# A change to a kernel

A Trainium2 kernel in Tile for eight cores. Each change is traced through the code before it is run; then its result is given, and at the end why.

## The inputs

From the reference program:

~~~python
kernel_name = 'mk_decoder_postln_d1_seqx_r8_197fe4'
~~~

The reference program's inputs, by name, type and shape, before any split over the cores:

~~~text
x: bfloat16 [16, 56, 256]
ctx_1024: bfloat16 [16, 1500, 128]
L0_attn_Wq: bfloat16 [16, 256, 16]
L0_attn_bq: bfloat16 [16, 16]
L0_attn_Wk: bfloat16 [16, 256, 16]
L0_attn_bk: bfloat16 [16, 16]
L0_attn_Wv: bfloat16 [16, 256, 16]
L0_attn_bv: bfloat16 [16, 16]
L0_attn_Wo: bfloat16 [256, 256]
L0_attn_bo: bfloat16 [256]
L0_xattn_Wq: bfloat16 [256, 2048]
L0_xattn_Wk: bfloat16 [128, 2048]
L0_xattn_Wv: bfloat16 [128, 2048]
L0_xattn_Wo: bfloat16 [2048, 256]
L0_xattn_gq: bfloat16 [128]
L0_xattn_gk: bfloat16 [128]
L0_ffn_proj1: bfloat16 [1024, 256]
L0_ffn_proj1_bias: bfloat16 [1024]
L0_ffn_proj2: bfloat16 [256, 1024]
L0_ffn_proj2_bias: bfloat16 [256]
L0_ffn_gate_w: bfloat16 [256, 8]
~~~

## The kernel

This version passes the check below.

~~~python
import ml_dtypes
import numpy as np
import concourse.bass as bass
import concourse.tile as tile
from concourse import mybir
F32 = mybir.dt.float32
BF16 = mybir.dt.bfloat16
AF = mybir.ActivationFunctionType
OP = mybir.AluOpType
AX = mybir.AxisListType
H = 16
Q = 56
KV = 1500
NB = 2
NEG = -3.0e38
ROWS = ("core_a", "core_b", "hbm")
GROUP = [list(range(8))]
def input_shard_spec():
    return {
        "x": (ROWS, None, None),
        "ctx_1024": (ROWS, None, None),
    }
def tables():
    p = np.arange(128)
    ident = np.eye(128)
    causal = np.where((np.arange(64)[None, :] <= (p % 64)[:, None]) & (np.arange(64)[None, :] < Q), 0.0, NEG)
    quad = ((p // 16) % 4)[:, None] == np.arange(4)[None, :]
    half = (p // 64)[:, None] == np.arange(2)[None, :]
    return np.concatenate([ident, causal, quad, half], axis=1).astype(ml_dtypes.bfloat16)
class Psum:
    def __init__(self, make, pool):
        self.make, self.pool, self.tile, self.users, self.slot = make, pool, None, 0, None
    def __call__(self):
        if self.tile is None:
            self.tile = self.make()
        return self.tile
class Plan:
    HOP, SLACK, SELF, EPS = 0.19, 0.3, 0.09, 0.06
    def __init__(self, slots, start):
        self.ops, self.slots, self.start = [], {k: [start] * n for k, n in slots.items()}, start
    def op(self, alts, fn=None, after=(), use=(), pri=0.0, at=0.0):
        if isinstance(alts, tuple):
            alts = [(alts[0], alts[1], fn)]
        for u in use:
            u.users += 1
        o = dict(alts=alts, after=[a for a in after if a is not None and a["end"] is None], use=list(use), pri=(pri, len(self.ops)), at=at)
        o.update(end=None, eng=None, left=0, kids=[])
        self.ops.append(o)
        return o
    def keep_warm(self, out):
        last, more = None, []
        for c in out:
            if c[3]["eng"] == "pe":
                if last is not None and any(a <= last < b for a, b in self.windows):
                    n = int((c[0] - last - 0.1) / 0.06)
                    if n > 0:
                        more.append((last + 0.001, -1, lambda n=n: self.filler(n), c[3]))
                last = c[3]["end"]
        return sorted(out + more, key=lambda c: c[:2])
    def run(self):
        free = {e: self.start for e in ("pe", "act", "dve", "pool")}
        ready, out, backlog = [], [], self.start
        for o in self.ops:
            o["left"] = len(o["after"])
            for a in o["after"]:
                a["kids"].append(o)
        def settle(o, eng, end):
            o["eng"], o["end"] = eng, end
            for u in o["use"]:
                u.users -= 1
                u.last = max(getattr(u, "last", 0.0), end)
                if u.users == 0 and u.slot is not None:
                    self.slots[u.pool].append(u.last + self.SLACK)
            for k in o["kids"]:
                k["left"] -= 1
                if k["left"] == 0:
                    admit(k)
        def admit(o):
            if callable(o["alts"]):
                o["alts"] = o["alts"]()
            if not o["alts"]:
                last = max(o["after"], key=lambda a: a["end"])
                settle(o, last["eng"], last["end"])
            else:
                ready.append(o)
        for o in [o for o in self.ops if o["left"] == 0]:
            admit(o)
        while ready:
            best = {}
            for o in ready:
                need = {}
                for u in o["use"]:
                    if u.slot is None:
                        need[u.pool] = need.get(u.pool, 0) + 1
                slot_at = o["at"]
                for p, n in need.items():
                    times = sorted(self.slots[p])
                    slot_at = max(slot_at, times[n - 1]) if len(times) >= n else float("inf")
                for alt in o["alts"]:
                    e = alt[0]
                    t = max(slot_at, free[e])
                    for a in o["after"]:
                        t = max(t, a["end"] + (self.SELF if a["eng"] == e and e != "pe" else 0.0 if a["eng"] == e else self.HOP if o["pri"][0] < 0 else self.SLACK))
                    if len(alt) > 3:
                        t = max(t, backlog - alt[3])
                    best.setdefault(e, []).append((t, o["pri"], alt, o))
            e = min(best, key=lambda e: min(c[0] for c in best[e]))
            t0 = min(c[0] for c in best[e])
            assert t0 < float("inf"), "no slot"
            t, _, alt, o = min((c for c in best[e] if c[0] <= t0 + self.EPS), key=lambda c: c[1])
            ready.remove(o)
            cost = alt[1] * (1.6 if e == "pe" and t < 12.0 else 1.0)
            for u in o["use"]:
                if u.slot is None:
                    times = sorted(self.slots[u.pool])
                    u.slot = times.pop(0)
                    self.slots[u.pool] = times
            free[e] = t + cost
            if len(alt) > 3:
                backlog = max(backlog, t + cost) + 1.09
            out.append((t, len(out), alt[2], o))
            o["t"] = t
            settle(o, e, t + cost)
        assert all(o["end"] is not None for o in self.ops), "unreached operations"
        out.sort(key=lambda c: c[:2])
        out = self.keep_warm(out)
        for c in out:
            c[2]()
        self.end = max(free.values(), default=0.0)
def mm(*cols):
    return sum(max(0.022, c / 2350.0) for c in cols)
def t_act(n, psum=True, ptr=0):
    return 0.000833 * n + (0.051 if psum else 0.093) + 0.093 * ptr
def t_dve(n, rate=1.04):
    return 0.00104 / 1.04 * rate * n + 0.07
def kernel(tc: tile.TileContext, ins: dict, outs: list) -> None:
    nc = tc.nc
    ins = {k: v[tuple(slice(None) for _ in v.shape)] for k, v in ins.items()}
    out = outs[0][:, :, :]
    pe, act, dve, pool, sp = nc.tensor, nc.scalar, nc.vector, nc.gpsimd, nc.sync
    tab_d = nc.inline_tensor(tables())
    with (
        nc.allow_low_precision(reason="bf16 operands, fp32 sums"),
        tc.sbuf_pool(name="w", bufs=1) as W,
        tc.sbuf_pool(name="work", bufs=2) as S,
        tc.psum_pool(name="kp", bufs=5) as KP,
        tc.psum_pool(name="av", bufs=2) as AV,
        tc.psum_pool(name="ss", bufs=1) as SSP,
    ):
        P = Plan({"kp": 5, "av": 2}, 8.8)
        def wt(name, shape, dt=BF16):
            return W.tile(shape, dt, name=name)
        def kp(name, shape, dt=F32, pool="kp"):
            pl = {"kp": KP, "av": AV}[pool]
            return Psum(lambda: pl.tile(shape, dt, name=name, tag=pool), pool)
        def st(name, shape, dt, bufs):
            box = []
            def get():
                if not box:
                    box.append(S.tile(shape, dt, name=name, tag=name, bufs=bufs))
                return box[0]
            return get
        tab = wt("tab", [128, 198])
        ctxn = wt("ctxn", [128, NB, 12, 130])
        wk = wt("wk", [128, H * 128])
        wv = wt("wv", [128, H * 128])
        wq = wt("wq", [128, 2, H * 128])
        wo = wt("wo", [128, H, 256])
        p1n = wt("p1n", [128, 8, 256])
        p2n = wt("p2n", [128, 2, 1024])
        sq_w = wt("sq_w", [128, H, 2, 16])
        sk_w = wt("sk_w", [128, H, 2, 16])
        sv_w = wt("sv_w", [128, H, 2, 16])
        so_w = wt("so_w", [128, 2, 256])
        x_in = wt("x_in", [128, 256])
        names = ("L0_attn_bq", "L0_attn_bk", "L0_attn_bv", "L0_attn_bo", "L0_xattn_gq", "L0_xattn_gk",
                 "L0_ffn_proj1_bias", "L0_ffn_proj2_bias")
        sizes = (256, 256, 256, 256, 128, 128, 1024, 256)
        row = {n: wt("r_" + n, [1, s]) for n, s in zip(names, sizes)}
        idle = wt("idle", [128, 512])
        ones = wt("ones", [128, 128])
        cx = [ins["ctx_1024"][b].rearrange("(p t) c -> p t c", t=12) for b in range(NB)]
        def ld_ctx(eng, b, k):
            eng.dma_start(ctxn[0:125, b, 4 * k : 4 * k + 4, 0:128], cx[b][:, 4 * k : 4 * k + 4, :])
        so_d = {w: ins[nm].rearrange("h (p j) d -> p h j d", j=2) for w, nm in (
            ("q", "L0_attn_Wq"), ("k", "L0_attn_Wk"), ("v", "L0_attn_Wv"))}
        wq_d = ins["L0_xattn_Wq"].rearrange("(c p) n -> p c n", p=128)
        def ld_row(eng, nm):
            n = ins[nm]
            n = n.rearrange("h d -> (h d)") if len(n.shape) == 2 else n
            eng.dma_start(row[nm][:], n.rearrange("(o e) -> o e", o=1))
        with tc.manual_schedule():
            dve.memset(x_in[:], 0.0)
            dve.memset(ones[:], 1.0)
            dve.memset(idle[:], 0.0)
            act.dma_start(x_in[0:Q, :], ins["x"][0])
            sp.dma_start(tab[:], tab_d[:, :])
            act.dma_start(x_in[64 : 64 + Q, :], ins["x"][1])
            sp.dma_start(sq_w[:], so_d["q"])
            act.dma_start(sk_w[:], so_d["k"])
            ld_row(sp, "L0_attn_bq")
            ld_row(act, "L0_attn_bk")
            sp.dma_start(wk[:, 0:1024], ins["L0_xattn_Wk"][:, 0:1024])
            ld_ctx(act, 0, 0)
            act.preload_act_table_set("natural_log_exp_and_others")
            sp.dma_start(sv_w[:], so_d["v"])
            sp.dma_start(wk[:, 1024:2048], ins["L0_xattn_Wk"][:, 1024:2048])
            for nm in names[2:]:
                ld_row(pool, nm)
            ld_ctx(sp, 0, 1)
            sp.dma_start(so_w[:], ins["L0_attn_Wo"].rearrange("(c p) e -> p c e", p=128))
            ld_ctx(sp, 0, 2)
            for k in range(2):
                sp.dma_start(wq[:, :, 1024 * k : 1024 * k + 1024], wq_d[:, :, 1024 * k : 1024 * k + 1024])
            for k in range(3):
                ld_ctx(sp, 1, k)
            sp.dma_start(wv[:], ins["L0_xattn_Wv"])
            sp.dma_start(wo[:], ins["L0_xattn_Wo"].rearrange("(h p) e -> p h e", p=128))
            sp.dma_start(p1n[:], ins["L0_ffn_proj1"].rearrange("(j p) e -> p j e", p=128))
            sp.dma_start(p2n[:], ins["L0_ffn_proj2"].rearrange("(c p) n -> p c n", p=128))
        AT = dict(x=11.9, tab=11.4, sq=12.9, sk=13.8, wk0=14.6, ctx00=15.4, sv=16.2, wk1=17.0, ctx01=17.7, so=18.1,
                  ctx02=18.8, wq0=20.4, wq1=22.0, ctx10=22.7, ctx11=23.4, ctx12=24.1, wv=25.6, wo=29.0, p1=30.6,
                  p2=32.2, bias=15.0)
        ident = tab[:, 0:128]
        causal = tab[:, 128:192]
        quad = tab[:, 192:196]
        half = tab[:, 196:198]
        epsk = wt("epsk", [128, 1], F32)
        dve.memset(epsk[:], 128.0e-5)
        eps1 = wt("eps1", [128, 1], F32)
        dve.memset(eps1[:], 1.0e-5)
        pool.memset(ctxn[:, :, :, 128:130], 1.0)
        ctxT = wt("ctxT", [128, 6, 504])
        pool.memset(ctxT[:, :, 500:504], 0.0)
        x2 = wt("x2", [128, 256])
        dve.memset(x2[:], 0.0)
        def rsqrt_op(dst, src, bias, n, scale=1.0, **kw):
            def go():
                tmp = S.tile([128, n], F32, name="ln_tmp", tag="ln_tmp")
                act.activation(tmp[:], src(), AF.Ln, bias=bias, scale=scale)
                act.activation(dst(), tmp[:], AF.Exp, scale=-0.5)
            return P.op(("act", 2 * t_act(n) + 0.1), go, **kw)
        def copy_op(dst, src, n, bf16, **kw):
            return P.op(
                [
                    ("dve", t_dve(n, 0.52 if bf16 else 1.04), lambda: dve.tensor_copy(dst(), src())),
                    ("act", t_act(n), lambda: act.copy(dst(), src())),
                ],
                **kw,
            )
        def layernorm_ops(r, dst, p0, n, after, use, pri):
            sl = slice(p0, p0 + n)
            stt = st("st", [128, 6], F32, 3)
            mv = st("mv", [128, 2], F32, 3)
            lt = st("lt", [128, 1], F32, 3)
            rstd = st("rstd", [128, 1], F32, 3)
            def stats():
                dve.bn_stats(stt()[sl], r())
                dve.bn_aggr(mv()[sl], stt()[sl])
            def root():
                act.activation(lt()[sl], mv()[sl, 1:2], AF.Ln, bias=eps1[sl])
                act.activation(rstd()[sl], lt()[sl], AF.Exp, scale=-0.5)
            a = P.op(("dve", 0.48), stats, after=after, use=use, pri=pri)
            a = P.op(("act", 0.42), root, after=[a], pri=pri)
            return P.op(
                ("dve", 0.45),
                lambda: dve.tensor_scalar(dst, r(), mv()[sl, 0:1], rstd()[sl], op0=OP.subtract, op1=OP.mult),
                after=[a],
                use=use,
                pri=pri,
            )
        warm = kp("warm", [128, 512], pool="av")
        def warm_up():
            for _ in range(6):
                pe.matmul(warm()[:], lhsT=ones[:], rhs=idle[:], start=True, stop=True)
        P.op(("pe", 2.4), warm_up, use=[warm], pri=-20, at=9.2)
        X = -10.0
        tp = kp("tp", [128, 2, 128], BF16)
        def x_transpose():
            for c in range(2):
                pe.transpose(tp()[:, c, :], x_in[:].rearrange("t (p j) -> t j p", j=2)[:, c, :], ident)
        a_tp = P.op(("pe", mm(128, 128)), x_transpose, use=[tp], pri=X, at=max(AT["x"], AT["tab"]))
        xT = wt("xT", [128, 2, 128])
        a_xT = P.op(("dve", 0.2), lambda: dve.tensor_copy(xT[:], tp()[:]), after=[a_tp], use=[tp], pri=X)
        xT2 = wt("xT2", [128, 2, NB, 2, 64])
        a_xT2 = P.op(
            ("pool", 1.1),
            lambda: pool.tensor_copy(
                xT2[:].rearrange("p c b r k -> p (c b) r k"),
                xT[:].rearrange("p c (b k) -> p (c b) k", b=NB).unsqueeze(2).to_broadcast([128, 4, 2, 64]),
            ),
            after=[a_xT],
            pri=X,
        )
        s_ps = [kp(f"s_ps{u}", [128, 8, 64], pool="av") for u in range(2)]
        def masked(u):
            pe.matmul(
                s_ps[u]()[:],
                lhsT=ident,
                rhs=causal.unsqueeze(1).to_broadcast([128, 8, 64]),
                start=True,
                stop=False,
                skip_group_check=True,
            )
        a_mask = [
            P.op(("pe", mm(512)), lambda u=u: masked(u), use=[s_ps[u]], pri=X, at=AT["tab"]) for u in range(2)
        ]
        qkw = [wt(f"qkw{i}", [128, 2, H, 16]) for i in range(2)]
        a_w = []
        for i, (raw, key) in enumerate(((sq_w, "sq"), (sk_w, "sk"))):
            src, dst = raw[:].rearrange("p h j d -> p j h d"), qkw[i]
            a_w.append(
                P.op(
                    [
                        ("dve", 0.2, lambda s=src, d=dst: dve.tensor_copy(d[:], s)),
                        ("act", 0.52, lambda s=src, d=dst: act.copy(d[:], s)),
                    ],
                    pri=X,
                    at=AT[key],
                )
            )
        qk_ps = [kp(f"qk_ps{i}", [128, 2, 128]) for i in range(2)]
        def project(i):
            for m in range(2):
                for c in range(2):
                    pe.matmul(
                        qk_ps[i]()[:, m, :],
                        lhsT=qkw[i][:, c, 8 * m : 8 * m + 8, :],
                        rhs=xT[:, c, :],
                        start=(c == 0),
                        stop=False,
                    )
                pe.matmul(
                    qk_ps[i]()[:, m, :],
                    lhsT=row[("L0_attn_bq", "L0_attn_bk")[i]][:, 128 * m : 128 * m + 128],
                    rhs=ones[0:1, :],
                    start=False,
                    stop=True,
                )
        a_qk = [
            P.op(("pe", mm(*[128] * 6)), lambda i=i: project(i), after=[a_xT, a_w[i]], use=[qk_ps[i]], pri=X)
            for i in range(2)
        ]
        qT = wt("qT", [128, 2, 128])
        a_qT = P.op(
            ("act", t_act(256)),
            lambda: act.activation(qT[:], qk_ps[0]()[:], AF.Copy, scale=0.25),
            after=[a_qk[0]],
            use=[qk_ps[0]],
            pri=X,
        )
        kbd = wt("kbd", [128, 2, NB, 4, 64])
        a_kbd = [
            P.op(
                ("dve", t_dve(512)),
                lambda m=m: dve.tensor_mul(
                    kbd[:, m],
                    qk_ps[1]()[:, m, :].rearrange("p (b k) -> p b k", b=NB).unsqueeze(2).to_broadcast([128, NB, 4, 64]),
                    quad.unsqueeze(1).unsqueeze(3).to_broadcast([128, NB, 4, 64]),
                ),
                after=[a_qk[1]],
                use=[qk_ps[1]],
                pri=X,
            )
            for m in range(2)
        ]
        mx = [wt(f"mx{u}", [128, 8], F32) for u in range(2)]
        s_sb = [wt(f"s_sb{u}", [128, 8, 64], F32) for u in range(2)]
        prob = [wt(f"prob{u}", [128, 8, 64]) for u in range(2)]
        pT = [wt(f"pT{u}", [128, 4, 128]) for u in range(2)]
        vbd = wt("vbd", [128, NB, 8, 34])
        y_ps = kp("y_ps", [128, 8, 34])
        def scores(u):
            for m in range(2):
                for b in range(NB):
                    pe.matmul(
                        s_ps[u]()[64 * b : 64 * b + 64, 4 * m : 4 * m + 4, :],
                        lhsT=qT[64 * u : 64 * u + 64, m, 64 * b : 64 * b + 64],
                        rhs=kbd[64 * u : 64 * u + 64, m, b],
                        start=False,
                        stop=True,
                        skip_group_check=True,
                    )
        def prob_t(u, ps):
            for g in range(4):
                pe.transpose(ps()[:, g, :], prob[u][:, 2 * g : 2 * g + 2, :], ident)
        def weigh(u):
            for g in range(4):
                pair = 4 * (g // 2) + 2 * u + g % 2
                for b in range(NB):
                    pe.matmul(
                        y_ps()[64 * b : 64 * b + 64, pair, :],
                        lhsT=pT[u][:, g, 64 * b : 64 * b + 64],
                        rhs=vbd[:, b, pair, :],
                        start=True,
                        stop=True,
                    )
        a_pT = []
        for u in range(2):
            a = P.op(("pe", 0.6), lambda u=u: scores(u), after=[a_qT, *a_kbd, a_mask[u]], use=[s_ps[u]], pri=X)
            a = P.op(
                ("dve", t_dve(512)),
                lambda u=u: dve.tensor_reduce(mx[u][:], s_ps[u]()[:], axis=AX.X, op=OP.max),
                after=[a],
                use=[s_ps[u]],
                pri=X,
            )
            a = P.op(
                ("dve", t_dve(512)),
                lambda u=u: dve.tensor_sub(s_sb[u][:], s_ps[u]()[:], mx[u][:].unsqueeze(2).to_broadcast([128, 8, 64])),
                after=[a],
                use=[s_ps[u]],
                pri=X,
            )
            a = P.op(
                ("act", t_act(512, False)),
                lambda u=u: act.activation(prob[u][:], s_sb[u][:], AF.Exp),
                after=[a],
                pri=X,
            )
            pt = kp(f"pt_ps{u}", [128, 4, 128], BF16)
            a = P.op(("pe", mm(*[128] * 4)), lambda u=u, pt=pt: prob_t(u, pt), after=[a], use=[pt], pri=X)
            a_pT.append(
                copy_op(lambda u=u: pT[u][:], lambda pt=pt: pt()[:], 512, True, after=[a], use=[pt], pri=X)
            )
        v_ps = kp("v_ps", [128, NB, 256])
        def project_v():
            for b in range(NB):
                for c in range(2):
                    pe.matmul(
                        v_ps()[:, b, :],
                        lhsT=xT2[:, c, b].rearrange("p r k -> p (r k)"),
                        rhs=sv_w[:, :, c, :],
                        start=(c == 0),
                        stop=False,
                    )
                pe.matmul(v_ps()[:, b, :], lhsT=ones[0:1, :], rhs=row["L0_attn_bv"][:], start=False, stop=True)
        def spread_v():
            dve.tensor_mul(
                vbd[:, :, :, 0:32].rearrange("p b g (r d) -> p (b g) r d", r=2),
                v_ps()[:].rearrange("p b (g r d) -> p (b g) r d", g=8, r=2),
                half.unsqueeze(1).unsqueeze(3).to_broadcast([128, 16, 2, 16]),
            )
        a_half = P.op(
            ("pool", 0.15),
            lambda: pool.tensor_copy(
                vbd[:, :, :, 32:34].rearrange("p b g r -> p (b g) r"), half.unsqueeze(1).to_broadcast([128, 16, 2])
            ),
            at=AT["tab"],
        )
        a = P.op(("pe", mm(*[256] * 6)), project_v, after=[a_xT2], use=[v_ps], pri=X, at=max(AT["sv"], AT["bias"]))
        a_vbd = P.op(("dve", t_dve(512)), spread_v, after=[a, a_half], use=[v_ps], pri=X)
        a_y = [
            P.op(("pe", mm(*[34] * 8)), lambda u=u: weigh(u), after=[a_pT[u], a_vbd], use=[y_ps], pri=X)
            for u in range(2)
        ]
        rs = wt("rs", [128, 8, 2], F32)
        y = wt("y", [128, 8, 2, 16])
        def mean():
            dve.reciprocal(rs[:], y_ps()[:, :, 32:34])
            dve.tensor_mul(
                y[:],
                y_ps()[:, :, 0:32].rearrange("p g (r d) -> p g r d", r=2),
                rs[:].unsqueeze(3).to_broadcast([128, 8, 2, 16]),
            )
        a = P.op(("dve", 0.6), mean, after=a_y, use=[y_ps], pri=X)
        yt_ps = kp("yt_ps", [128, 2, 128], BF16)
        def y_transpose():
            for m in range(2):
                pe.transpose(yt_ps()[:, m, :], y[:, 4 * m : 4 * m + 4], ident)
        a = P.op(("pe", mm(128, 128)), y_transpose, after=[a], use=[yt_ps], pri=X)
        yT = wt("yT", [128, 2, 128])
        a_yT = P.op(("dve", 0.2), lambda: dve.tensor_copy(yT[:], yt_ps()[:]), after=[a], use=[yt_ps], pri=X)
        o_ps = kp("o_ps", [128, 256])
        def project_o(part):
            if part == 0:
                pe.matmul(o_ps()[:], lhsT=ident, rhs=x_in[:], start=True, stop=False)
                pe.matmul(o_ps()[:], lhsT=ones[0:1, :], rhs=row["L0_attn_bo"][:], start=False, stop=False)
            else:
                for m in range(2):
                    pe.matmul(o_ps()[:], lhsT=yT[:, m, :], rhs=so_w[:, m, :], start=False, stop=(m == 1))
        a = P.op(("pe", mm(256, 256)), lambda: project_o(0), after=a_y, use=[o_ps], pri=X, at=AT["bias"])
        a = P.op(("pe", mm(256, 256)), lambda: project_o(1), after=[a, a_yT], use=[o_ps], pri=X)
        x1 = wt("x1", [128, 256])
        a_x1 = layernorm_ops(lambda: o_ps()[:], x1[:], 0, 128, [a], [o_ps], X)
        x1t_ps = kp("x1t_ps", [128, 2, 128], BF16)
        def x1_transpose():
            for c in range(2):
                pe.transpose(x1t_ps()[:, c, :], x1[:, 128 * c : 128 * c + 128], ident)
        a = P.op(("pe", mm(128, 128)), x1_transpose, after=[a_x1], use=[x1t_ps], pri=X)
        x1T = wt("x1T", [128, 2, 128])
        a_x1T = P.op(("dve", 0.2), lambda: dve.tensor_copy(x1T[:], x1t_ps()[:]), after=[a], use=[x1t_ps], pri=X)
        g2r = wt("g2r", [1, 128], F32)
        g2 = wt("g2", [128, 1], F32)
        one32 = wt("one32", [1, 1], F32)
        dve.memset(one32[:], 1.0)
        g2_ps = kp("g2_ps", [128, 1])
        flag = wt("flag", [1, 1], mybir.dt.int32)
        gmax = wt("gmax", [1, 1], F32)
        def bound():
            dve.tensor_reduce(gmax[:], g2r[:], axis=AX.X, op=OP.max, apply_absolute_value=True)
            dve.tensor_scalar(flag[:], gmax[:], 5.0, None, op0=OP.is_gt)
        wkT = wt("wkT", [128, H, 128])
        a = P.op(
            ("dve", 0.2),
            lambda: dve.tensor_mul(g2r[:], row["L0_xattn_gq"][:], row["L0_xattn_gk"][:]),
            at=16.0,
        )
        a = P.op(
            ("pe", 0.1),
            lambda: pe.matmul(g2_ps()[:], lhsT=g2r[:], rhs=one32[:], start=True, stop=True),
            after=[a],
            use=[g2_ps],
        )
        P.op(("dve", 0.3), bound, after=[a], pri=50.0, at=40.0)
        a_g2 = P.op(("dve", 0.07), lambda: dve.tensor_copy(g2[:], g2_ps()[:]), after=[a], use=[g2_ps])
        def wk_transpose(g, ps):
            for i in range(8):
                h = 8 * g + i
                pe.transpose(ps()[:, i, :], wk[:, 128 * h : 128 * h + 128], ident)
        a_wkT = []
        for g in range(2):
            ps = kp("t_ps", [128, 8, 128], BF16)
            a = P.op(("pe", mm(*[128] * 8)), lambda g=g, ps=ps: wk_transpose(g, ps), use=[ps], pri=2.0, at=20.0, after=[a_g2])
            dst = wkT[:, 8 * g : 8 * g + 8, :].rearrange("p a b -> p (a b)")
            a_wkT.append(
                P.op(
                    [
                        ("dve", 0.65, lambda d=dst, ps=ps: dve.tensor_scalar(
                            d, ps()[:].rearrange("p a b -> p (a b)"), g2[:], None, op0=OP.mult)),
                        ("act", 1.0, lambda d=dst, ps=ps: act.activation(
                            d, ps()[:].rearrange("p a b -> p (a b)"), AF.Copy, scale=g2[:])),
                    ],
                    after=[a],
                    use=[ps],
                    pri=2.0,
                )
            )
        qp = wt("qp", [128, NB, H, Q])
        def queries(b, g, pri):
            q_ps = kp("q_ps", [128, 8, Q])
            qs = st("qs", [128, 8, Q], BF16, 3)
            qr = st("qr", [128, 8, Q], BF16, 3)
            rq = st("rq", [128, 8 * Q], F32, 3)
            m_ps = kp("m_ps", [128, 8 * Q])
            qp_ps = kp("qp_ps", [128, 8, Q])
            def proj():
                for i in range(8):
                    h = 8 * g + i
                    for c in range(2):
                        pe.matmul(
                            q_ps()[:, i, :],
                            lhsT=wq[:, c, 128 * h : 128 * h + 128],
                            rhs=x1T[:, c, 64 * b : 64 * b + Q],
                            start=(c == 0),
                            stop=(c == 1),
                        )
            def fold():
                for i in range(8):
                    pe.matmul(qp_ps()[:, i], lhsT=wkT[:, 8 * g + i, :], rhs=qr()[:, i, :], start=True, stop=True)
            a0 = P.op(("pe", mm(*[56] * 16)), proj, after=[a_x1T], use=[q_ps], pri=pri, at=AT["wq1"])
            a = P.op(("act", t_act(448)), lambda: act.activation(qs()[:], q_ps()[:], AF.Square), after=[a0], use=[q_ps], pri=pri)
            a1 = P.op(("dve", t_dve(448)), lambda: dve.tensor_copy(qr()[:], q_ps()[:]), after=[a0], use=[q_ps], pri=pri)
            a = P.op(
                ("pe", mm(448)),
                lambda: pe.matmul(m_ps()[:], lhsT=ones[:], rhs=qs()[:].rearrange("p a b -> p (a b)"), start=True, stop=True),
                after=[a],
                use=[m_ps],
                pri=pri,
            )
            a = rsqrt_op(
                lambda: rq()[:], lambda: m_ps()[:], eps1[:], 8 * Q, scale=1.0 / 128, after=[a], use=[m_ps], pri=pri
            )
            a1 = P.op(("pe", mm(*[56] * 8)), fold, after=[a1, a_wkT[g]], use=[qp_ps], pri=pri)
            return P.op(
                ("dve", t_dve(448)),
                lambda: dve.tensor_mul(
                    qp[:, b, 8 * g : 8 * g + 8, :].rearrange("p a b -> p (a b)"),
                    qp_ps()[:].rearrange("p a b -> p (a b)"),
                    rq()[:],
                ),
                after=[a, a1],
                use=[qp_ps],
                pri=pri,
            )
        a_qp = {(b, g): queries(b, g, X + 1 if b == 0 else 1.5) for b in range(NB) for g in range(2)}
        def ctx_transpose(blk, pri):
            b, k = divmod(blk, 3)
            ps = kp("c_ps", [128, 4, 128], BF16)
            def go():
                for i in range(4):
                    pe.transpose(ps()[:, i, 0:125], ctxn[0:125, b, 4 * k + i, 0:128], ident[0:125, 0:125])
            a = P.op(("pe", mm(*[128] * 4)), go, use=[ps], pri=pri, at=AT[f"ctx{b}{k}"])
            dst = ctxT[:, blk, 0:500].rearrange("p (t k) -> p t k", t=4)
            return copy_op(lambda: dst, lambda: ps()[:, :, 0:125], 500, True, after=[a], use=[ps], pri=pri)
        p1T = wt("p1T", [128, 2, 1024])
        p2T = wt("p2T", [128, 8, 256])
        a_ffn = []
        def ffn_weights(c, pri):
            ps1, ps2 = kp("t_ps", [128, 8, 128], BF16), kp("t_ps", [128, 8, 128], BF16)
            def go(ps, which):
                for j in range(8):
                    src = p1n[:, j, 128 * c : 128 * c + 128] if which == 0 else p2n[:, c, 128 * j : 128 * j + 128]
                    pe.transpose(ps()[:, j, :], src, ident)
            a = P.op(("pe", mm(*[128] * 8)), lambda: go(ps1, 0), use=[ps1], pri=pri, at=AT["p1"])
            a_ffn.append(copy_op(lambda: p1T[:, c, :], lambda: ps1()[:].rearrange("p a b -> p (a b)"), 1024, True, after=[a], use=[ps1], pri=pri))
            a = P.op(("pe", mm(*[128] * 8)), lambda: go(ps2, 1), use=[ps2], pri=pri, at=AT["p2"])
            a_ffn.append(copy_op(lambda: p2T[:, :, 128 * c : 128 * c + 128], lambda: ps2()[:], 1024, True, after=[a], use=[ps2], pri=pri))
        ss_all = SSP.tile([128, 512], F32, name="ss_all")
        ss_ps = ss_all[:, 0:384].rearrange("p (a t h) -> p a t h", a=6, t=4)
        rk = wt("rk", [128, 6, 4, H], F32)
        final = wt("final", [128, 256])
        def norms(blk, pri):
            a_ct = ctx_transpose(blk, pri - 0.5)
            done = []
            for h in range(H):
                ps = kp("k_ps", [128, 512])
                sq = st("sq", [128, 504], BF16, 14)
                kc = st("kc", [128, 504], BF16, 5)
                pick = {}
                def proj(h=h, ps=ps):
                    pe.matmul(
                        ps()[:, 0:503],
                        lhsT=wk[:, 128 * h : 128 * h + 128],
                        rhs=ctxT[:, blk, 0:503],
                        start=True,
                        stop=True,
                    )
                def by_act(ps=ps, sq=sq):
                    act.activation(sq()[:, 0:503], ps()[:, 0:503], AF.Square)
                def by_dve(ps=ps, kc=kc):
                    dve.tensor_copy(kc()[:, 0:503], ps()[:, 0:503])
                def by_pool(sq=sq, kc=kc):
                    pool.tensor_mul(sq()[:, 0:503], kc()[:, 0:503], kc()[:, 0:503])
                def reduce(h=h, sq=sq):
                    for t in range(4):
                        pe.matmul(
                            ss_ps[:, blk, t, h : h + 1],
                            lhsT=sq()[:, 125 * t : 125 * t + 128],
                            rhs=ones[:, 0:1],
                            start=True,
                            stop=True,
                        )
                a = P.op(("pe", mm(503)), proj, after=[a_ct], use=[ps], pri=pri, at=AT["wk0" if h < 8 else "wk1"])
                e = P.op([("act", t_act(503), by_act), ("dve", t_dve(503), by_dve, 1.5)], after=[a], use=[ps], pri=pri)
                a = P.op(lambda e=e, f=by_pool: [("pool", 1.09, f)] if e["eng"] == "dve" else [], after=[e], pri=pri)
                done.append(P.op(("pe", 0.085), reduce, after=[a], pri=pri - 0.2))
            return rsqrt_op(
                lambda: rk[:, blk].rearrange("p a b -> p (a b)"),
                lambda: ss_ps[:, blk].rearrange("p a b -> p (a b)"),
                epsk[:],
                64,
                after=done,
                pri=pri - 0.3,
            )
        def weighted(b, av, tt, pr):
            for i in range(7):
                w_ = pr()[0:125, 128 * i : 128 * i + 128]
                if i < 6:
                    parts = [(av[i // 3], 129 * (i % 3), 0, 129)]
                else:
                    parts = [(av[0], 387, 0, 125), (av[1], 387, 125, 129)]
                for a_, at, lo, hi in parts:
                    pe.matmul(
                        a_()[:, at : at + hi - lo],
                        lhsT=w_,
                        rhs=ctxn[0:125, b, tt, lo:hi],
                        start=(tt == 0 and i % 3 == 0 and i < 6),
                        stop=(tt == 11),
                        skip_group_check=True,
                    )
        def attend(blk, av, a_rk, last, pri):
            b = blk // 3
            for t in range(4):
                tt = 4 * (blk % 3) + t
                sc = st("sc", [128, H, Q], F32, 3)
                pr = st("pr", [128, H * Q], BF16, 5)
                both = []
                for g in range(2):
                    ps = kp("st_ps", [128, 8, Q])
                    def score(g=g, t=t, ps=ps):
                        pe.matmul(
                            ps()[:],
                            lhsT=ctxT[:, blk, 125 * t : 125 * t + 128],
                            rhs=qp[:, b, 8 * g : 8 * g + 8, :],
                            start=True,
                            stop=True,
                        )
                    def scale(g=g, t=t, ps=ps, sc=sc):
                        dve.tensor_mul(
                            sc()[:, 8 * g : 8 * g + 8],
                            ps()[:],
                            rk[:, blk, t, 8 * g : 8 * g + 8].unsqueeze(2).to_broadcast([128, 8, Q]),
                        )
                    a = P.op(("pe", mm(448)), score, after=[a_rk, a_qp[b, g]], use=[ps], pri=pri)
                    both.append(P.op(("dve", t_dve(448)), scale, after=[a], use=[ps], pri=pri))
                a = P.op(
                    ("act", t_act(896, False)),
                    lambda sc=sc, pr=pr: act.activation(pr()[:], sc()[:].rearrange("p a b -> p (a b)"), AF.Exp),
                    after=both,
                    pri=pri,
                )
                last = P.op(("pe", mm(*[129] * 7) + 0.01), lambda tt=tt, pr=pr: weighted(b, av, tt, pr), after=[a, last], use=av, pri=pri)
            return last
        def attend_shifted(b, av):
            def scaled(tt):
                blk, t = 3 * b + tt // 4, tt % 4
                sc = S.tile([128, H, Q], F32, name="sc", tag="sc", bufs=3)
                for g in range(2):
                    ps = KP.tile([128, 8, Q], F32, name="sf_ps", tag="kp")
                    pe.matmul(
                        ps[:],
                        lhsT=ctxT[:, blk, 125 * t : 125 * t + 128],
                        rhs=qp[:, b, 8 * g : 8 * g + 8, :],
                        start=True,
                        stop=True,
                    )
                    dve.tensor_mul(
                        sc[:, 8 * g : 8 * g + 8],
                        ps[:],
                        rk[:, blk, t, 8 * g : 8 * g + 8].unsqueeze(2).to_broadcast([128, 8, Q]),
                    )
                return sc[:].rearrange("p a b -> p (a b)")
            top = wt(f"top{b}", [128, H * Q], F32)
            dve.memset(top[:], -3.0e38)
            for tt in range(12):
                sc = scaled(tt)
                dve.tensor_max(top[0:125], top[0:125], sc[0:125])
            topb = S.tile([128, H * Q], BF16, name="topb", tag="topb", bufs=1)
            dve.tensor_copy(topb[:], top[:])
            tt_ps = KP.tile([128, 7, 128], BF16, name="tt_ps", tag="kp")
            for i in range(7):
                pe.transpose(tt_ps[:, i, :], topb[:, 128 * i : 128 * i + 128], ident)
            m32 = S.tile([128, 7], F32, name="m32", tag="m32", bufs=1)
            dve.tensor_reduce(m32[:], tt_ps[:], axis=AX.X, op=OP.max)
            mrep = S.tile([128, 7, 128], BF16, name="mrep", tag="mrep", bufs=1)
            dve.tensor_copy(mrep[:], m32[:].unsqueeze(2).to_broadcast([128, 7, 128]))
            for i in range(7):
                mb_ps = KP.tile([128, 128], F32, name="mb_ps", tag="kp")
                pe.matmul(mb_ps[:], lhsT=mrep[:, i, :], rhs=ident, start=True, stop=True)
                dve.tensor_copy(top[:, 128 * i : 128 * i + 128], mb_ps[:])
            for tt in range(12):
                sc = scaled(tt)
                dve.tensor_sub(sc, sc, top[:])
                pr = S.tile([128, H * Q], BF16, name="pr", tag="pr", bufs=5)
                act.activation(pr[:], sc, AF.Exp)
                weighted(b, av, tt, lambda pr=pr: pr)
        PARTS = ((0, 6), (6, 11), (11, 16))
        def values(b, av, last, pri):
            p0 = 64 * b
            rows_ = slice(p0, p0 + Q)
            an = st("an", [128, 7, 128], BF16, 2)
            rd = st("rd", [128, 7], F32, 2)
            aT = st("aT", [128, H * Q], BF16, 2)
            oT = st("oT", [128, H, Q], BF16, 2)
            def v(k):
                return av[k]()[:, 0:387].rearrange("p (n c) -> p n c", c=129)
            def recip():
                for k in range(2):
                    dve.reciprocal(rd()[:, 3 * k : 3 * k + 3], v(k)[:, :, 128])
                dve.reciprocal(rd()[:, 6:7], av[1]()[:, 390:391])
            def norm(k):
                dve.tensor_mul(
                    an()[:, 3 * k : 3 * k + 3, :],
                    v(k)[:, :, 0:128],
                    rd()[:, 3 * k : 3 * k + 3].unsqueeze(2).to_broadcast([128, 3, 128]),
                )
            def norm6():
                dve.tensor_scalar(an()[:, 6, 0:125], av[0]()[:, 387:512], rd()[:, 6:7], None, op0=OP.mult)
            def norm1():
                for i in range(3, 6):
                    act.activation(an()[:, i, :], v(1)[:, i - 3, 0:128], AF.Copy, scale=rd()[:, i : i + 1])
                act.activation(an()[:, 6, 125:128], av[1]()[:, 387:390], AF.Copy, scale=rd()[:, 6:7])
            a_r = P.op(("dve", 0.25), recip, after=[last], use=av, pri=pri)
            n0 = P.op(("dve", t_dve(384)), lambda: norm(0), after=[a_r], use=av, pri=pri)
            n6 = P.op(("dve", t_dve(125) + 0.1), norm6, after=[a_r], use=av, pri=pri)
            n1 = P.op(("act", 0.9), norm1, after=[a_r], use=av, pri=pri)
            at_ps = [kp("at_ps", [128, 3, 128], BF16), kp("at_ps", [128, 4, 128], BF16)]
            def trans(k):
                for i in range(3 + k):
                    pe.transpose(at_ps[k]()[:, i, :], an()[:, 3 * k + i, :], ident)
            a0 = P.op(("pe", mm(*[128] * 3)), lambda: trans(0), after=[n0], use=[at_ps[0]], pri=pri)
            a1 = P.op(("pe", mm(*[128] * 4)), lambda: trans(1), after=[n1, n6], use=[at_ps[1]], pri=pri)
            a0 = copy_op(lambda: aT()[:, 0:384], lambda: at_ps[0]()[:].rearrange("p a b -> p (a b)"), 384, True, after=[a0], use=[at_ps[0]], pri=pri)
            a1 = copy_op(lambda: aT()[:, 384:896], lambda: at_ps[1]()[:].rearrange("p a b -> p (a b)"), 512, True, after=[a1], use=[at_ps[1]], pri=pri)
            a_o = []
            for lo, hi in PARTS:
                ps = kp("ot_ps", [128, hi - lo, Q])
                def head(lo=lo, hi=hi, ps=ps):
                    for h in range(lo, hi):
                        pe.matmul(
                            ps()[:, h - lo, :],
                            lhsT=wv[:, 128 * h : 128 * h + 128],
                            rhs=aT()[:, Q * h : Q * h + Q],
                            start=True,
                            stop=True,
                        )
                a = P.op(("pe", mm(*[64] * (hi - lo))), head, after=[a0] + ([a1] if hi > 6 else []), use=[ps], pri=pri, at=AT["wv"])
                a_o.append(copy_op(lambda lo=lo, hi=hi: oT()[:, lo:hi], lambda ps=ps: ps()[:], Q * (hi - lo), False, after=[a], use=[ps], pri=pri))
            xt = kp("xot_ps", [128, 2, Q])
            xo = kp("xo_ps", [128, 256])
            xoT = st("xoT", [128, 2, Q], BF16, 2)
            def resid():
                pe.matmul(xo()[rows_], lhsT=ident[:, p0 : p0 + Q], rhs=x1[:], start=True, stop=False, skip_group_check=True)
            def out_proj(lo, hi):
                for h in range(lo, hi):
                    for c in range(2):
                        pe.matmul(
                            xt()[:, c, :],
                            lhsT=wo[:, h, 128 * c : 128 * c + 128],
                            rhs=oT()[:, h, :],
                            start=(h == 0 and c == 0),
                            stop=(h == 15),
                            skip_group_check=True,
                        )
            def back():
                for c in range(2):
                    pe.matmul(
                        xo()[rows_, 128 * c : 128 * c + 128],
                        lhsT=xoT()[:, c, :],
                        rhs=ident,
                        start=False,
                        stop=True,
                        skip_group_check=True,
                    )
            a = None
            for (lo, hi), o_ in zip(PARTS, a_o):
                a = P.op(("pe", mm(*[64] * (2 * (hi - lo)))), lambda lo=lo, hi=hi: out_proj(lo, hi), after=[a, o_], use=[xt], pri=pri, at=AT["wo"])
            a = P.op(("dve", t_dve(112)), lambda: dve.tensor_copy(xoT()[:], xt()[:]), after=[a], use=[xt], pri=pri)
            a_r = P.op(("pe", mm(256)), resid, after=[a0], use=[xo], pri=pri)
            a = P.op(("pe", mm(128, 128)), back, after=[a, a_r], use=[xo], pri=pri)
            return layernorm_ops(lambda: xo()[rows_], x2[rows_], p0, Q, [a], [xo], pri)
        def ffn(after):
            X = -30
            xt_ps = kp("xt_ps", [128, 2, 128], BF16)
            x2T = wt("x2T", [128, 2, 128])
            hT = wt("hT", [128, 8, 128])
            def trans():
                for c in range(2):
                    pe.transpose(xt_ps()[:, c, :], x2[:, 128 * c : 128 * c + 128], ident)
            a = P.op(("pe", mm(128, 128)), trans, after=after, use=[xt_ps], pri=X)
            a_t = P.op(("dve", 0.2), lambda: dve.tensor_copy(x2T[:], xt_ps()[:]), after=[a], use=[xt_ps], pri=X)
            a_h = []
            for g in range(2):
                ps = kp("h_ps", [128, 4, 128])
                def bias(g=g, ps=ps):
                    for i in range(4):
                        j = 4 * g + i
                        pe.matmul(
                            ps()[:, i, :],
                            lhsT=row["L0_ffn_proj1_bias"][:, 128 * j : 128 * j + 128],
                            rhs=ones[0:1, :],
                            start=(i == 0),
                            stop=False,
                            skip_group_check=True,
                        )
                def up(g=g, ps=ps):
                    for i in range(4):
                        j = 4 * g + i
                        for c in range(2):
                            pe.matmul(
                                ps()[:, i, :],
                                lhsT=p1T[:, c, 128 * j : 128 * j + 128],
                                rhs=x2T[:, c, :],
                                start=False,
                                stop=(c == 1),
                                skip_group_check=True,
                            )
                a = P.op(("pe", mm(*[128] * 4)), bias, after=[], use=[ps], pri=X)
                a = P.op(("pe", mm(*[128] * 8)), up, after=[a, a_t, *a_ffn], use=[ps], pri=X)
                a_h.append(
                    P.op(
                        ("act", t_act(512)),
                        lambda g=g, ps=ps: act.activation(hT[:, 4 * g : 4 * g + 4, :], ps()[:], AF.Gelu),
                        after=[a],
                        use=[ps],
                        pri=X,
                    )
                )
            P.op(("act", 1.3), lambda: act.preload_act_table_set("natural_log_exp_and_others"), after=a_h, pri=X)
            f_ps = kp("f_ps", [128, 256])
            def resid():
                pe.matmul(f_ps()[:], lhsT=ones[0:1, :], rhs=row["L0_ffn_proj2_bias"][:], start=True, stop=False)
                pe.matmul(f_ps()[:], lhsT=ident, rhs=x2[:], start=False, stop=False)
            def down(g):
                for j in range(4 * g, 4 * g + 4):
                    pe.matmul(f_ps()[:], lhsT=hT[:, j, :], rhs=p2T[:, j, :], start=False, stop=(j == 7))
            a = P.op(("pe", mm(256, 256)), resid, after=after, use=[f_ps], pri=X)
            for g in range(2):
                a = P.op(("pe", mm(*[256] * 4)), lambda g=g: down(g), after=[a, a_h[g]], use=[f_ps], pri=X)
            layernorm_ops(lambda: f_ps()[:], final[:], 0, 128, [a], [f_ps], X)
        A0 = 3.1
        a_rk = [norms(blk, 1.0 + blk) for blk in range(6)]
        av = [kp(f"av{k}", [128, 512], pool="av") for k in range(2)]
        last = None
        for blk in range(3):
            last = attend(blk, av, a_rk[blk], last, blk + A0)
        values(0, av, last, 3.0)
        for c in range(2):
            ffn_weights(c, 3.2)
        av2 = [kp(f"av{k}", [128, 512], pool="av") for k in range(2)]
        last = None
        for blk in range(3, 6):
            last = attend(blk, av2, a_rk[blk], last, blk + A0)
        def filler(n):
            for _ in range(n):
                pe.matmul(ss_all[:, 384:512], lhsT=ones[:], rhs=idle[:, 0:128], start=True, stop=True)
        P.filler, P.windows = filler, [(9.0, 24.0), (90.0, 200.0)]
        engines = {getattr(mybir.EngineType, n) for n in ("PE", "Activation", "DVE", "Pool")}
        with tc.manual_schedule(engines=engines):
            P.run()
            end = P.end
            unsafe = nc.values_load(flag[0:1, 0:1], skip_runtime_bounds_check_because="only compared with 0")
            with tc.If(unsafe != 0):
                attend_shifted(0, av2)
                P = Plan({"kp": 5, "av": 0}, end)
                values(0, av2, None, 0.0)
                P.filler, P.windows = filler, []
                P.run()
                attend_shifted(1, av2)
            P = Plan({"kp": 5, "av": 0}, end)
            ffn([values(1, av2, None, -20)])
            P.filler, P.windows = filler, [(0.0, 200.0)]
            P.run()
        every = wt("every", [128, 8, 256])
        with tc.collective(replica_groups=GROUP, shared_outs=[every[:]], sems=1) as cc:
            (recv,) = cc.sems
            cc.remote_dma_broadcast_einops(every[:], final[:], remote_sem=recv, repeat="R p f -> S p R f")
            cc.wait_inc(recv, 16, acquire=[every[:]])
        o4 = out.rearrange("(r b) i e -> b i r e", b=NB)
        for b in range(NB):
            nc.sync.dma_start(o4[b], every[64 * b : 64 * b + Q])
~~~

## The check

Each version is built for the chip and then run in the instruction-level simulator with its race detector on. The run must end, and the outputs must be finite and agree with the reference within bounds. A version can fail by a data race, a semaphore race, a deadlock, NaN or inf, wrong values, a read of memory that it has not written, or a refusal by the build. The simulator fills memory that was never written with NaN and refuses most reads of bytes that still belong to an earlier tile. Tile gives a tile its slot at its first write; tiles of one tag take their slots in the order in which the code first writes them, while other ready work may be reordered; a deadlock over slots is found when the kernel is built.

## Change 1, to the kernel above

~~~diff
--- before.py
+++ after.py
@@ -512,7 +512,7 @@
             after=[a],
             use=[g2_ps],
         )
-        P.op(("dve", 0.3), bound, after=[a], pri=50.0, at=40.0)
+        a_flag = P.op(("dve", 0.3), bound, after=[a], pri=50.0, at=40.0)
         a_g2 = P.op(("dve", 0.07), lambda: dve.tensor_copy(g2[:], g2_ps()[:]), after=[a], use=[g2_ps])
         def wk_transpose(g, ps):
             for i in range(8):
@@ -539,9 +539,9 @@
         qp = wt("qp", [128, NB, H, Q])
         def queries(b, g, pri):
             q_ps = kp("q_ps", [128, 8, Q])
-            qs = st("qs", [128, 8, Q], BF16, 3)
-            qr = st("qr", [128, 8, Q], BF16, 3)
-            rq = st("rq", [128, 8 * Q], F32, 3)
+            qs = st("qs", [128, 8, Q], BF16, 4)
+            qr = st("qr", [128, 8, Q], BF16, 4)
+            rq = st("rq", [128, 8 * Q], F32, 4)
             m_ps = kp("m_ps", [128, 8 * Q])
             qp_ps = kp("qp_ps", [128, 8, Q])
             def proj():
@@ -833,8 +833,8 @@
         def ffn(after):
             X = -30
             xt_ps = kp("xt_ps", [128, 2, 128], BF16)
-            x2T = wt("x2T", [128, 2, 128])
-            hT = wt("hT", [128, 8, 128])
+            x2T = S.tile([128, 2, 128], BF16, name="x2T", tag="x2T")
+            hT = S.tile([128, 8, 128], BF16, name="hT", tag="hT")
             def trans():
                 for c in range(2):
                     pe.transpose(xt_ps()[:, c, :], x2[:, 128 * c : 128 * c + 128], ident)
@@ -895,7 +895,7 @@
         last = None
         for blk in range(3):
             last = attend(blk, av, a_rk[blk], last, blk + A0)
-        values(0, av, last, 3.0)
+        x2_0 = values(0, av, last, 3.0)
         for c in range(2):
             ffn_weights(c, 3.2)
         av2 = [kp(f"av{k}", [128, 512], pool="av") for k in range(2)]
@@ -905,23 +905,26 @@
         def filler(n):
             for _ in range(n):
                 pe.matmul(ss_all[:, 384:512], lhsT=ones[:], rhs=idle[:, 0:128], start=True, stop=True)
-        P.filler, P.windows = filler, [(9.0, 24.0), (90.0, 200.0)]
+        unsafe = []
+        def read_flag():
+            unsafe.append(nc.values_load(flag[0:1, 0:1], skip_runtime_bounds_check_because="only compared with 0"))
+        P.op(("pool", 0.1), read_flag, after=[a_flag], at=50.0, pri=-40)
+        ffn([x2_0, values(1, av2, last, -20)])
+        P.filler, P.windows = filler, [(9.0, 24.0), (88.0, 200.0)]
         engines = {getattr(mybir.EngineType, n) for n in ("PE", "Activation", "DVE", "Pool")}
         with tc.manual_schedule(engines=engines):
             P.run()
             end = P.end
-            unsafe = nc.values_load(flag[0:1, 0:1], skip_runtime_bounds_check_because="only compared with 0")
-            with tc.If(unsafe != 0):
-                attend_shifted(0, av2)
-                P = Plan({"kp": 5, "av": 0}, end)
-                values(0, av2, None, 0.0)
-                P.filler, P.windows = filler, []
-                P.run()
-                attend_shifted(1, av2)
-            P = Plan({"kp": 5, "av": 0}, end)
-            ffn([values(1, av2, None, -20)])
-            P.filler, P.windows = filler, [(0.0, 200.0)]
-            P.run()
+            with tc.If(unsafe[0] != 0):
+                again = []
+                for b in range(NB):
+                    attend_shifted(b, av2)
+                    P = Plan({"kp": 5, "av": 0}, end)
+                    again.append(values(b, av2, None, 0.0))
+                    if b == 1:
+                        ffn(again)
+                    P.filler, P.windows = filler, []
+                    P.run()
         every = wt("every", [128, 8, 256])
         with tc.collective(replica_groups=GROUP, shared_outs=[every[:]], sems=1) as cc:
             (recv,) = cc.sems
~~~

### Trace

**Step 1. The hunks.**
- `a_flag` names the `bound` op.
- `qs`, `qr`, `rq` go from 3 to 4 buffers (SBUF tags of pool `work`).
- `x2T`, `hT` move from pool `w` (bufs 1) to `S.tile` with their own tags (bufs 2).
- `x2_0` keeps the last op of `values(0, ...)`.
- `read_flag` becomes a planned op that calls `nc.values_load`. `ffn([x2_0, values(1, av2, last, -20)])` joins the main plan, and the second window begins at 88.
- The If now redoes both batches and the whole ffn. The unconditional second plan is gone.

**Step 2. Is the flag written before it is read?** `bound` writes `gmax` and then `flag` on DVE, with `at=40.0`. `read_flag` has `after=[a_flag]`, `at=50.0`, so its function is called later in the sorted `out` list. That puts the load behind the write in program order, and Tile derives the cross-engine wait. `unsafe[0]` is read after `P.run()`, which has executed `read_flag`, so the list is not empty. The call is still made inside `manual_schedule(engines=engines)`. No later code rewrites the value.

**Step 3. SBUF space and slots.** The added buffers take 896 + 896 + 1792 bytes. The second slots of `x2T` and `hT` take 512 + 2048. Growth is about 6 KiB. The large tiles of `w` sum to about 102 KiB, and those of `work` to about 75 KiB (`sq` 14112, `sc` 10752, `pr` 8960, `rq` 7168 and the rest). About 177 KiB is well below the roughly 208 KiB usable that the Trainium skill gives on its SBUF page.

`ffn` is called twice, and `x2T`, `hT` have two slots, so the second call gets fresh ones. The four `queries` calls now have one `qs`, `qr`, `rq` each.

**Step 4. What does `ffn` do in the main plan?** `bias` has `after=[]`, `pri=X` with X = -30, and `at` 0. At start 8.8 both bias ops are ready on PE, and nothing else on PE is: `warm` has 9.2, the masks 11.4, the x transpose 11.9. Both `h_ps` tiles therefore take a `kp` slot at once and hold it until the Gelu of the end. Three of five `kp` slots remain for the body.

The operands: `row["L0_ffn_proj1_bias"]` is loaded by `ld_row(pool, nm)` and `ones` is memset, both issued earlier. PE waits for that DMA, which waits for nothing on PE. Each `h_ps` is [128,4,128] fp32 = 2048 bytes, one bank of its own. The start at i = 0 clears the bits there, later writes to other columns overwrite, and the `up` matmuls add. Other groups lie in other banks.

**Step 5. Can three slots starve the plan (`assert ... "no slot"`)?** A cycle needs holders that wait for another slot.
- First chain: `qk_ps` and `v_ps` are freed by ACT or DVE alone. `y_ps` waits for `pt_ps1`, one further slot. `o_ps` waits for `yt_ps`, and comes only after both `weigh` calls, so `y_ps` is freed by `mean` without a slot.
- Queries: `qp_ps` waits for `m_ps`. Three `qp_ps` with no `m_ps` would be fatal. A `q_ps` frees only after both Square and copy. At that point `m_ps` of that query is ready, has the same priority as its fold, and was created earlier (smaller index), so it takes the slot first. It then frees through `rsqrt_op` alone.
- Values: `xo` and `xt` are held while `ot_ps` uses the third slot, which its copy frees. Batch 0 has priority 3, before the batch 1 attention at 6.1, so it should be finished before `values(1)` starts.
- The removed second plan already ran `values(1)` with both `h_ps` held out of 5, so three slots suffice for that part. `f_ps` comes when both x2 halves are done, and `xt_ps` still has a slot.

No starving cycle appears.

**Step 6. SBUF tags that the plan does not count.** `pr` has 5, `sc` 3, `sq` 14, `kc` 5. Could ACT's exp run more than five `pr` ahead of `weighted` while `av2` waits for slots? The release path is `recip`, `norm`, `norm6`, `norm1`, none of which needs a `kp` slot, at priority 3 against 6.1. That is about 2 µs against 0.84 µs per exp, so two or three ahead. For `sq` and `kc`, fewer `k_ps` slots shorten the lead. The order of `sc` writes against exp cannot be run by hand completely; this remains the residual risk of a slot deadlock.

**Step 7. The order of data in the main tail.** `values(1)` is now `after=[last]`, so `recip` follows the last `weighted` of `av2`. `x2` rows 0..55 and 64..119 come from the two layernorms, the rest from the early memset. The x2 transpose and `resid` have both ops in `after`. `up` also has `*a_ffn`, filled by `ffn_weights` before `ffn` is called. The Gelu and the preload follow all attention exps by dependency. The two remaining Ln/Exp of the final layernorm use the set that was preloaded, or one loaded before them.

**Step 8. The filler at 88..200.** It writes `ss_all[:, 384:512]`. The start clears bits, not data, in that bank, and every `ss_ps` column is a single start/stop matmul. The last `rk` read depends on all reduces, and Tile orders same-bank accesses. This closes.

**Step 9. The If.** For each b, `attend_shifted(b, av2)` rewrites `av2` with start at tt = 0. A new `Plan` has `av: 0`, but `av2` has `slot` set, so none is requested. `settle` appends to an existing key.

At b = 1, `again[0]` has `end` set and the filter `a["end"] is None` drops it. That is harmless, since its code is already emitted and Tile tracks `x2`. `a_ffn` is dropped likewise. `layernorm_ops` and the `st` tags rotate into slots whose earlier users are complete. `top0` and `top1` are allocated once each. On the safe path `final` already holds the main plan's result; on the other path it is overwritten before the collective, which reads it after the If.

**Step 10. Weighing.** The riskiest new access is the early `bias` write that pins two `kp` banks. It closes through `use=[ps]` in the plan's slot accounting and the self-releasing holders. The flag read closes through `after=[a_flag]`. What remains is a shifted schedule in which an uncounted SBUF tag could deadlock at build, possible but not shown. The forecast is a pass, with a slot deadlock as the most likely failure.

Verdict before the run: it passes the check (chance of passing: 70 in 100).

### Result

The version passed the check.

## Why change 1 passed

A near version deadlocked:

~~~text
concourse.bass_interp.DeadlockException: Deadlock detected!
Tile qr_638 (needed by I-639, InstTensorCopy from kernel.py::563) is waiting for a slot of tag 'qr' (without tag= or offset=, a tile's tag is its name) of pool 'work' (bufs=3); all of that tag's slots are held by qr_531, qr_539, qr_608.
If the tiles on a line above must be live at the same time, raise bufs= for their tag or give some of them another tag.
Core 0, ins I-641, InstActivation from kernel.py::562 deadlocked waiting for instruction I-639, InstTensorCopy from kernel.py::563 to complete in instruction I-641
[cut]
~~~

From that version to this one:

~~~diff
--- before.py
+++ after.py
@@ -540,7 +540,7 @@
         def queries(b, g, pri):
             q_ps = kp("q_ps", [128, 8, Q])
-            qs = st("qs", [128, 8, Q], BF16, 3)
-            qr = st("qr", [128, 8, Q], BF16, 3)
-            rq = st("rq", [128, 8 * Q], F32, 3)
+            qs = st("qs", [128, 8, Q], BF16, 4)
+            qr = st("qr", [128, 8, Q], BF16, 4)
+            rq = st("rq", [128, 8 * Q], F32, 4)
             m_ps = kp("m_ps", [128, 8 * Q])
             qp_ps = kp("qp_ps", [128, 8, Q])
~~~

The place most likely to break is tag `qr` of pool `work`. `queries` is called four times (two batches, two groups), and each call first writes its `qr` in the DVE copy. The matmuls in `fold` read it, so its slot is released only after them. `Plan` counts the PSUM pools `kp` and `av` but no SBUF tag, so its order may put a fourth copy ahead of the folds that must free a slot.

The near version, with `bufs=3`, shows this: `qr_638` waits in I-639 while `qr_531`, `qr_539` and `qr_608` hold every slot, and the activation I-641 waits for I-639. The cycle's remainder is cut. Likely a pending fold stands on PE behind work that needs I-641's output.

With `BF16, 4` each of the four calls has its own slot. No fourth write waits, and nothing calls `queries` again in the If. The old kernel passed with 3. What protected it there is likely its order: `ffn` was not in the main plan, so the two `h_ps` tiles did not hold two of the five `kp` slots from the start (not run separately).

The rule comes from the message and the code: tiles of one tag live at once need as many `bufs`.

On a chip. No chip run of this version is shown, and a pass in the simulator leaves that open.

The trace in hindsight. Step 3 decided it with "one `qs`, `qr`, `rq` each", which is the real protection, but did not name the slot deadlock that it prevents. Its 6144 bytes of growth recount correctly. Step 5 checked only `kp` slots. Step 6 saw that SBUF tags are not counted, yet named only `pr`, `sc`, `sq`, `kc` and left out `qr`; its "two or three ahead" for `pr` was an estimate. Step 10 named the `bias` banks as the riskiest access, while the near run broke at `qr`. The result settles step 6's doubt: no slot deadlock in those tags in the order built. The slot deadlock feared in step 10 is absent from this version.

To carry over. When work moved into a planned schedule takes PSUM slots early, count for each SBUF tag the planner does not track how many tiles can be written before the first one's last reader is issued, and compare that with `bufs`.
